# A change to a kernel

A Trainium2 kernel in raw Bass. Each change is traced through the code before it is run; then its result is given, and at the end why.

## The inputs

From the reference program:

~~~python
kernel_name = 'mk_gnn_resnorm_d1_gnn_r8_d41a4d'
_drawn_inputs = setup_inputs
def setup_inputs(seed: int=0):
    np.random.seed(seed)
    _w = jnp.asarray
    def _rec_inputs():
        import jax
        import jax.numpy as jnp
        _gk = jax.random.key(seed)
        x = -0.0001978 + 0.9998 * jax.random.normal(jax.random.fold_in(_gk, 1), (12500, 64), jnp.float32)
        _s = jax.random.randint(jax.random.fold_in(_gk, 2), (100000,), 0, 12500, jnp.int32)
        _d = jax.random.randint(jax.random.fold_in(_gk, 3), (100000,), 0, 12500, jnp.int32)
        _loop = jnp.arange(12500, dtype=jnp.int32)
        src = jnp.concatenate([_s, _d, _loop])
        dst = jnp.concatenate([_d, _s, _loop])
        _o = jnp.argsort(dst, stable=True)
        src = src[_o]
        dst = dst[_o]
        edge_attr_64 = 5.93493e-05 + 1.00006 * jax.random.normal(jax.random.fold_in(_gk, 11), (212500, 64), jnp.float32)
        return (x, src, dst, edge_attr_64)
    x, src, dst, edge_attr_64 = _rec_inputs()
    def _L0_gnn_setup():
        import jax, jax.numpy as jnp
        import numpy as np
        N = 12500
        E = 150000
        D = 64
        def leaky_relu(x, slope=0.2):
            return jnp.where(x >= 0, x, slope * x)
        key = jax.random.key(seed)
        ks = jax.random.split(key, 10)
        indices = jax.random.randint(ks[0], (2, E), 0, N, dtype=jnp.int64)
        features = jax.random.normal(ks[1], (N, D), dtype=jnp.float32)
        e_r = jax.random.normal(ks[2], (E, D), dtype=jnp.float32)
        s = 1.0 / np.sqrt(D)
        W1_w = jax.random.normal(ks[3], (D, D), dtype=jnp.float32) * s
        W1_b = jax.random.normal(ks[4], (D,), dtype=jnp.float32) * s
        W2_w = jax.random.normal(ks[5], (D, D), dtype=jnp.float32) * s
        W2_b = jax.random.normal(ks[6], (D,), dtype=jnp.float32) * s
        Watt_w = jax.random.normal(ks[7], (D, D), dtype=jnp.float32) * s
        Watt_b = jax.random.normal(ks[8], (D,), dtype=jnp.float32) * s
        return {'indices': indices, 'features': features, 'e_r': e_r, 'num_nodes': N, 'W1_w': W1_w, 'W1_b': W1_b, 'W2_w': W2_w, 'W2_b': W2_b, 'Watt_w': Watt_w, 'Watt_b': Watt_b}
    _L0_gnn_all = _L0_gnn_setup()
    _L0_gnn_in = {k: v for k, v in _L0_gnn_all.items() if k in ('W1_w', 'W1_b', 'W2_w', 'W2_b', 'Watt_w', 'Watt_b')}
    del _L0_gnn_all
    return {'x': x, 'src': src, 'dst': dst, 'edge_attr_64': edge_attr_64, 'L0_gnn_W1_w': _L0_gnn_in['W1_w'], 'L0_gnn_W1_b': _L0_gnn_in['W1_b'], 'L0_gnn_W2_w': _L0_gnn_in['W2_w'], 'L0_gnn_W2_b': _L0_gnn_in['W2_b'], 'L0_gnn_Watt_w': _L0_gnn_in['Watt_w'], 'L0_gnn_Watt_b': _L0_gnn_in['Watt_b']}
def setup_inputs(seed=0):
    import zlib
    import numpy as np
    out = dict(_drawn_inputs(seed))
    spreads = {}
    factors = {'L0_gnn_Watt_b': 4.767}
    for name, (base, spread) in spreads.items():
        noise = np.random.default_rng([zlib.crc32(name.encode()), seed]).standard_normal(out[name].shape)
        drawn = base * np.exp(spread * noise) if base else spread * noise
        out[name] = jnp.asarray(drawn.astype(out[name].dtype))
    for name, factor in factors.items():
        out[name] = (out[name] * factor).astype(out[name].dtype)
    return out
~~~

## The kernel

This version passes the check below. Parts that the changes do not touch are left out, as marked.

~~~python
from contextlib import ExitStack
import concourse.bass as bass
from concourse import mybir
ALU = mybir.AluOpType
ACT = mybir.ActivationFunctionType
AX = mybir.AxisListType
F32 = mybir.dt.float32
BF16 = mybir.dt.bfloat16
I32 = mybir.dt.int32
P = 128
MAIN = 16
TAIL = 3
TILES = MAIN + TAIL
CHUNK = 4
SEARCH_ROW = 1700
STEP = 7
MASKED = float(2 ** 100)
LOWEST = -3.0e38
SLOPE = 0.2
EPS_ALPHA = 1e-9
EPS_NORM = 1e-5
def gnn_layer(nc, x, src, dst, edge_attr, w1, b1, w2, b2, watt, batt, out):
    N, D = x.shape
    E, = src.shape
    BLOCKS = (N + P - 1) // P
    LAST_NODES = N - (BLOCKS - 1) * P
    WINDOW = TILES * P
    ROWS = E // SEARCH_ROW
    STEPS = BLOCKS // STEP
    CHUNKS = [range(a, min(a + CHUNK, TILES)) for a in range(0, TILES, CHUNK)]
    NC = len(CHUNKS)
    LOADS = 6
    assert D == 64 and ROWS * SEARCH_ROW == E and STEPS * STEP == BLOCKS
    assert BLOCKS % 2 == 0 and BLOCKS + 1 <= P and ROWS <= P and E >= WINDOW
    with ExitStack() as ctx:
        def sb(name, shape, dt=F32):
            return ctx.enter_context(nc.sbuf_tensor(name, shape, dt))
        def bank(name, dt=F32):
            return ctx.enter_context(nc.psum_tensor(name, [P, 512 * 4 // mybir.dt.size(dt)], dt))
        def sem(name):
            return ctx.enter_context(nc.semaphore(name))
        table = nc.dram_tensor("table", (N, 2 * D), F32, kind="Internal").ap()
        ident = sb("ident", [P, P])
        ident16 = sb("ident16", [P, P], BF16)
        iota_f = sb("iota_f", [P, P])
        iota_i = sb("iota_i", [P, P], I32)
        sel = sb("sel", [3 * TILES, TILES, P], BF16)
# ... lines 48 to 60 left out
        negbig = sb("negbig", [P, 1])
# ... lines 62 to 83 left out
        got = [sb(f"got{q}", [P, TILES, 2 * D]) for q in range(2)]
        base = sb("base", [P, 1])
        dst_rel = [sb(f"dst_rel{q}", [P, TILES]) for q in range(2)]
        hot = [sb(f"hot{q}", [P, TILES, P]) for q in range(2)]
        hotT = [sb(f"hotT{q}", [P, TILES, P], BF16) for q in range(2)]
        mask = [sb(f"mask{q}", [P, TILES, P], BF16) for q in range(2)]
        raw = [sb(f"raw{q}", [P, TILES]) for q in range(2)]
        scaled = sb("scaled", [P, TILES])
        score = sb("score", [P, TILES])
        score3 = sb("score3", [P, TILES, 3], BF16)
        rest1 = sb("rest1", [P, TILES])
        rest2 = sb("rest2", [P, TILES])
        score3T = sb("score3T", [3 * TILES, P], BF16)
# ... lines 97 to 101 left out
        edge_max = sb("edge_max", [P, TILES])
        below_max = sb("below_max", [P, TILES])
        arg = sb("arg", [P, TILES])
        weighted = sb("weighted", [P, TILES, D + 1])
        den = sb("den", [P, 1])
        rden = sb("rden", [P, 1])
# ... lines 108 to 110 left out
        z1 = sb("z1", [P, D])
        z2 = sb("z2", [P, D])
# ... lines 113 to 119 left out
        ps_hotT = [bank(f"ps_hotT{i}") for i in range(2)]
        ps_sc = [bank(f"ps_sc{i}") for i in range(2)]
        ps_acc = bank("ps_acc")
        ps_misc = bank("ps_misc")
        m_sT = ps_misc[:, 0:64]
# ... lines 125 to 131 left out
        pool_c = sem("pool_c")
# ... lines 133 to 150 left out
        hot_built = sem("hot_built")
        hotT_ps = sem("hotT_ps")
        hotT_sb = sem("hotT_sb")
# ... lines 154 to 158 left out
        split_done = sem("split_done")
        sT_ps = sem("sT_ps")
        sT_sb = sem("sT_sb")
        sc_ready = sem("sc_ready")
# ... lines 163 to 165 left out
        arg_done = sem("arg_done")
        exp_done = sem("exp_done")
        weights_done = sem("weights_done")
        summed = sem("summed")
# ... lines 170 to 179 left out
        own = {name: sem(f"dve_{name}") for name in
               ("rel", "base", "scaled", "score", "s0", "r1", "s1", "r2", "nmax", "m0", "q1", "m1", "q2",
                "emax", "bmax", "den", "rden", "z1", "z2", "y", "bn", "aggr")}
        block = ctx.enter_context(nc.Block())
        def pipeline(e, step):
            step(0, 0)
            step(1, 1)
            with e.Fori(1, BLOCKS // 2 - 1) as pair:
                for q in range(2):
                    step(pair * 2 + q, q)
            step(BLOCKS - 2, 0)
            step(BLOCKS - 1, 1)
        def known(b):
            return isinstance(b, int)
        def half(b, q):
            return b // 2 if known(b) else (b - q) // 2
# ... lines 196 to 244 left out
        def _(pool):
            pool.memset(x_sb[:, BLOCKS - 1, :], 0.0).then_inc(pool_c, 1)
            pool.dma_start(table[:, D:2 * D], x).then_inc(x_copied, 16)
            pool.memset(ident[:, :], 0.0).then_inc(pool_c, 1)
            pool.wait_ge(pool_c, 2)
            pool.affine_select(out=ident[:, :], in_=ident[:, :], compare_op=ALU.not_equal, fill=1.0,
                               base=0, pattern=[[-1, P]], channel_multiplier=1).then_inc(pool_c, 1)
            pool.iota(iota_i[:, :], pattern=[[1, P]], base=0, channel_multiplier=0).then_inc(pool_c, 1)
            pool.iota(bound_i[:, :], pattern=[[0, 1]], base=0, channel_multiplier=P).then_inc(pool_c, 1)
            pool.iota(bound_row_i[:, :], pattern=[[P, P]], base=0, channel_multiplier=0).then_inc(pool_c, 1)
            pool.memset(sel[:, :, :], 1.0).then_inc(pool_c, 1)
            pool.wait_ge(pool_c, 7)
            pool.affine_select(out=sel[:, :, :], in_=sel[:, :, :], compare_op=ALU.is_ge, fill=0.0,
                               base=0, pattern=[[-3, TILES], [0, P]], channel_multiplier=1).then_inc(pool_c, 1)
            pool.wait_ge(pool_c, 8)
            pool.affine_select(out=sel[:, :, :], in_=sel[:, :, :], compare_op=ALU.is_ge, fill=0.0,
                               base=2, pattern=[[3, TILES], [0, P]], channel_multiplier=-1).then_inc(pool_c, 1)
            for q in range(2):
                pool.memset(got[q][:, MAIN:TILES, :], 0.0).then_inc(pool_c, 1)
            pool.wait_ge(pool_c, 11)
            pool.wait_ge(row_ready, 1)
            pool.indirect_dma_start(rows_i[0:BLOCKS + 1, :], None, dst.rearrange("(r c) -> r c", r=ROWS),
                                    bass.IndirectOffsetOnAxis(ap=row_idx[0:BLOCKS + 1, :], axis=0),
                                    bounds_check=ROWS - 1, oob_is_err=True).then_inc(rows_got, 16)
            pool.wait_ge(windows_ready, 1)
            pool.wait_ge(x_copied, 16)
            pool.wait_ge(h_out, 16 * (STEPS + 1))
            def gather(b, q):
                pool.wait_ge(loaded[q], (half(b, q) + 1) * (16 * LOADS))
                if not known(b) or b >= 2:
                    pool.wait_ge(weights_done, (b - 1) * NC)
                n = pool.value_load(count_i[0:1, bass.ds(b, 1)] if not known(b) else count_i[0:1, b:b + 1],
                                    min_val=0, max_val=E)
                for c, tiles in enumerate(CHUNKS):
                    for g in tiles:
                        def one():
                            pool.indirect_dma_start(got[q][:, g, :], None, table,
                                                    bass.IndirectOffsetOnAxis(ap=src_i[q][:, g:g + 1], axis=0),
                                                    bounds_check=N - 1, oob_is_err=True)\
                                .then_inc(gathered[q][c], 16)
# ... lines 285 to 290 left out
                                pool.inc_swdge_sem([gathered[q][c]], [16], mode="add")
            pipeline(pool, gather)
        @block.scalar
        def _(act):
# ... lines 295 to 297 left out
            act.wait_ge(first_ps, 1)
            act.activation(first_row[0:1, :], ps_acc[0:1, 128:256], ACT.Copy).then_inc(first_ready, 1)
            with act.Fori(0, STEPS) as s:
                act.wait_ge(xT_ps, s + 1)
                act.activation(xT[:, 0:4, :], ps_hd[0][0:D, :].rearrange("p (b n) -> p b n", n=P), ACT.Copy)
                act.activation(xT[:, 4:STEP, :],
                               ps_hd[1][0:D, 0:(STEP - 4) * P].rearrange("p (b n) -> p b n", n=P),
                               ACT.Copy).then_inc(xT_sb, 1)
            def copy_hot(b, q):
                for c, tiles in enumerate(CHUNKS):
                    act.wait_ge(hotT_ps, b * NC + (c + 1))
                    a, z = tiles[0], tiles[-1] + 1
                    ps = ps_hotT[(q + c) % 2][:, 0:(z - a) * P].rearrange("p (g e) -> p g e", e=P)
                    act.activation(hotT[q][:, a:z, :], ps, ACT.Copy)
                    act.activation(mask[q][:, a:z, :], ps, ACT.Identity, bias=negbig[:, 0:1],
                                   scale=MASKED).then_inc(hotT_sb, 1)
            def tanh(b, q, c):
                a, z = CHUNKS[c][0], CHUNKS[c][-1] + 1
                act.wait_ge(added, b * NC + (c + 1))
                act.activation(edge[q][:, a:z, :], edge[q][:, a:z, :], ACT.Tanh).then_inc(tanh_done, 1)
            def weigh(b, q):
                act.wait_ge(arg_done, b + 1)
                if not known(b) or b >= 1:
                    act.wait_ge(summed, b)
                act.activation(weighted[:, :, D], arg[:, :], ACT.Exp).then_inc(exp_done, 1)
                act.wait_ge(exp_done, b + 1)
                for c, tiles in enumerate(CHUNKS):
                    for g in tiles:
                        last = act.activation(weighted[:, g, 0:D], got[q][:, g, D:2 * D], ACT.Copy,
                                              scale=weighted[:, g, D:D + 1])
                    last.then_inc(weights_done, 1)
            def finish(b):
                act.wait_ge(spT_ps, b + 1)
                act.activation(sum_prodT[:, :], m_spT, ACT.Copy).then_inc(spT_sb, 1)
            def behind(b, q, part):
                if part == 0:
                    act.wait_ge(sT_ps, b + 1)
                    act.activation(score3T[:, :], m_sT.bitcast(BF16)[0:3 * TILES, :], ACT.Copy).then_inc(sT_sb, 1)
                elif part == 1:
                    weigh(b, q)
                else:
                    finish(b)
            copy_hot(0, 0)
            def step(b, q):
                lag = not known(b) or b >= 1
                if lag:
                    behind(b - 1, 1 - q, 0)
                tanh(b, q, 0)
                tanh(b, q, 1)
                tanh(b, q, 2)
                if lag:
                    behind(b - 1, 1 - q, 1)
                tanh(b, q, 3)
                if not known(b) or b + 1 < BLOCKS:
                    copy_hot(b + 1, 1 - q)
                tanh(b, q, 4)
                if lag:
                    behind(b - 1, 1 - q, 2)
            pipeline(act, step)
            for part in range(3):
                behind(BLOCKS - 1, 1, part)
            act.wait_ge(y_done, BLOCKS)
            act.activation(std[:, :], stats[:, :, 1], ACT.Sqrt, bias=eps_col[:, 0:1]).then_inc(std_ready, 1)
        @block.tensor
        def _(pe):
            pe.wait_ge(pool_c, 3)
            pe.wait_ge(w_in, 16 * 6)
            pe.transpose(ps_misc[0:D, 0:D], watt_sb[:, :], ident[0:D, 0:D])
# ... lines 366 to 381 left out
            def project(s):
# ... lines 383 to 385 left out
                for k in range(STEP):
                    last = pe.matmul(ps_sc[1][:, k * D:(k + 1) * D], xT[:, k, :], wattT[:, :],
                                     start=True, stop=True)
                last.then_inc(h_ps, 1)
            for s in range(STEPS):
                transpose_x(s)
                project(s)
            def transpose_hot(b, q):
                for c, tiles in enumerate(CHUNKS):
                    pe.wait_ge(hot_built, b * NC + (c + 1))
                    if not known(b) or b * NC + c >= 2:
                        pe.wait_ge(hotT_sb, b * NC + (c - 1))
                    for k, g in enumerate(tiles):
                        last = pe.transpose(ps_hotT[(q + c) % 2][:, k * P:(k + 1) * P], hot[q][:, g, :], ident[:, :])
                    last.then_inc(hotT_ps, 1)
            def expand(b, q, c):
                if c == 0:
                    pe.wait_ge(hotT_sb, (b + 1) * NC)
                if not known(b) or b * NC + c >= 2:
                    pe.wait_ge(hd_used, b * NC + (c - 1))
                for k, g in enumerate(CHUNKS[c]):
                    for part in range(3):
                        rhs = h3[:, b, part, :] if known(b) else \
                            h3[:, bass.ds(b, 1), part, :].rearrange("p a d -> p (a d)")
                        last = pe.matmul(ps_hd[(q + c) % 2][:, k * D:(k + 1) * D], hotT[q][:, g, :], rhs,
                                         start=(part == 0), stop=(part == 2))
                last.then_inc(hd_ready, 1)
            def transpose_scores(b):
                pe.wait_ge(pool_c, 11)
                pe.wait_ge(split_done, b + 1)
                pe.transpose(m_sT.bitcast(BF16)[0:3 * TILES, :], score3[:, :, :].rearrange("p g s -> p (g s)"),
                             ident16[:, :]).then_inc(sT_ps, 1)
            def spread_scores(b, q):
                pe.wait_ge(sT_sb, b + 1)
                for c, tiles in enumerate(CHUNKS):
                    if not known(b) or b * NC + c >= 2:
                        pe.wait_ge(sc_used, b * NC + (c - 1))
                    for k, g in enumerate(tiles):
                        last = pe.matmul(ps_sc[(q + c) % 2][:, k * P:(k + 1) * P], sel[:, g, :], score3T[:, :],
                                         start=True, stop=True)
                    last.then_inc(sc_ready, 1)
            def spread_max(b, q):
                pe.wait_ge(max_split, b + 1)
                for g in range(TILES):
                    last = pe.matmul(m_max[:, 3 * g:3 * g + 3], hotT[q][:, g, :], max3[:, :],
                                     start=True, stop=True)
                last.then_inc(max_ps, 1)
            def sum_edges(b, q):
                if not known(b) or b >= 1:
                    pe.wait_ge(h_neigh_done, b)
                for c, tiles in enumerate(CHUNKS):
                    pe.wait_ge(weights_done, b * NC + (c + 1))
                    for g in tiles:
                        last = pe.matmul(ps_acc[:, 0:D + 1], hot[q][:, g, :], weighted[:, g, :],
                                         start=(g == 0), stop=(g == TILES - 1))
                last.then_inc(summed, 1)
            def finish(b):
                pe.wait_ge(sp_done, b + 1)
                pe.transpose(m_spT, sum_prod[:, :], ident[:, :]).then_inc(spT_ps, 1)
                pe.wait_ge(spT_sb, b + 1)
                pe.matmul(m_out, sum_prodT[:, :], w12T[:, :], start=True, stop=True).then_inc(out_ps, 1)
            pe.wait_ge(h3_ready, 1)
            transpose_hot(0, 0)
            def step(b, q):
                lag = not known(b) or b >= 1
                expand(b, q, 0)
                if lag:
                    transpose_scores(b - 1)
                    spread_scores(b - 1, 1 - q)
                expand(b, q, 1)
                if lag:
                    spread_max(b - 1, 1 - q)
                expand(b, q, 2)
                expand(b, q, 3)
                if lag:
                    sum_edges(b - 1, 1 - q)
                if not known(b) or b + 1 < BLOCKS:
                    transpose_hot(b + 1, 1 - q)
                expand(b, q, 4)
                if lag:
                    finish(b - 1)
            pipeline(pe, step)
# ... lines 468 to 471 left out
            sum_edges(b, 1)
            finish(b)
        @block.vector
        def _(dve):
            done = [0]
            def link(ins):
                done[0] += 1
                ins.then_inc(dve_c, 1)
                dve.wait_ge(dve_c, done[0])
            dve.memset(ones[:, :], 1.0)
            dve.memset(negbig[:, :], -MASKED)
# ... lines 483 to 485 left out
            dve.wait_ge(pool_c, 11)
            dve.tensor_copy(ident16[:, :], ident[:, :])
            dve.tensor_copy(iota_f[:, :], iota_i[:, :])
# ... lines 489 to 524 left out
            dve.wait_ge(h3_ready, 1)
            def chain(name, ins, count):
                ins.then_inc(own[name], 1)
                dve.wait_ge(own[name], count + 1)
            def build_hot(b, q):
                dve.wait_ge(loaded[q], (half(b, q) + 1) * (16 * LOADS))
                if not known(b) or b >= 2:
                    dve.wait_ge(summed, b - 1)
                chain("rel", dve.tensor_scalar(dst_rel[q][:, :], dst_i[q][:, :], base[:, 0:1], None,
                                               ALU.subtract), b)
                chain("base", dve.tensor_scalar(base[:, :], base[:, :], float(P), None, ALU.add), b)
                for c, tiles in enumerate(CHUNKS):
                    for g in tiles:
                        last = dve.tensor_scalar(hot[q][:, g, :], iota_f[:, :], dst_rel[q][:, g:g + 1], None,
                                                 ALU.is_equal)
                    last.then_inc(hot_built, 1)
            def add(b, q, c):
                a, z = CHUNKS[c][0], CHUNKS[c][-1] + 1
                dve.wait_ge(gathered[q][c], (half(b, q) + 1) * (16 * (z - a)))
                dve.tensor_tensor(edge[q][:, a:z, :], edge[q][:, a:z, :], got[q][:, a:z, 0:D],
                                  ALU.add).then_inc(added, 1)
            def dot(b, q, c):
                a, z = CHUNKS[c][0], CHUNKS[c][-1] + 1
                dve.wait_ge(tanh_done, b * NC + (c + 1))
                dve.wait_ge(hd_ready, b * NC + (c + 1))
                ps = ps_hd[(q + c) % 2][:, 0:(z - a) * D].rearrange("p (g d) -> p g d", d=D)
                dve.tensor_tensor(edge[q][:, a:z, :], edge[q][:, a:z, :], ps, ALU.mult).then_inc(hd_used, 1)
                dve.wait_ge(hd_used, b * NC + (c + 1))
                dve.tensor_reduce(raw[q][:, a:z], edge[q][:, a:z, :], AX.X, ALU.add).then_inc(scored, 1)
            def split_scores(b, q):
                dve.wait_ge(scored, (b + 1) * NC)
                chain("scaled", dve.tensor_scalar(scaled[:, :], raw[q][:, :], D ** -0.5, None, ALU.mult), b)
                chain("score", dve.scalar_tensor_tensor(out=score[:, :], in0=scaled[:, :], scalar=SLOPE,
                                                        in1=scaled[:, :], op0=ALU.mult, op1=ALU.max), b)
                chain("s0", dve.tensor_copy(score3[:, :, 0], score[:, :]), b)
                chain("r1", dve.tensor_tensor(rest1[:, :], score[:, :], score3[:, :, 0], ALU.subtract), b)
                chain("s1", dve.tensor_copy(score3[:, :, 1], rest1[:, :]), b)
                chain("r2", dve.tensor_tensor(rest2[:, :], rest1[:, :], score3[:, :, 1], ALU.subtract), b)
                dve.tensor_copy(score3[:, :, 2], rest2[:, :]).then_inc(split_done, 1)
            def take_max(b, q):
                for c, tiles in enumerate(CHUNKS):
                    n = len(tiles) * P
                    dve.wait_ge(pool_c, 11)
                    dve.wait_ge(sc_ready, b * NC + (c + 1))
                    m = mask[q][:, tiles[0]:tiles[-1] + 1, :].rearrange("p g e -> p (g e)")
                    dve.tensor_tensor_reduce(
                        out=m, in0=ps_sc[(q + c) % 2][:, 0:n], in1=m,
                        scale=1.0, scalar=LOWEST, op0=ALU.add, op1=ALU.max,
                        accum_out=chunk_max[:, c:c + 1]).then_inc(sc_used, 1)
                dve.wait_ge(sc_used, (b + 1) * NC)
                chain("nmax", dve.tensor_reduce(node_max[:, :], chunk_max[:, :], AX.X, ALU.max), b)
                chain("m0", dve.tensor_copy(max3[:, 0:1], node_max[:, :]), b)
                chain("q1", dve.tensor_tensor(mrest1[:, :], node_max[:, :], max3[:, 0:1], ALU.subtract), b)
                chain("m1", dve.tensor_copy(max3[:, 1:2], mrest1[:, :]), b)
                chain("q2", dve.tensor_tensor(mrest2[:, :], mrest1[:, :], max3[:, 1:2], ALU.subtract), b)
                dve.tensor_copy(max3[:, 2:3], mrest2[:, :]).then_inc(max_split, 1)
            def exponents(b):
                dve.wait_ge(max_ps, b + 1)
                chain("emax", dve.tensor_reduce(edge_max[:, :], m_max.rearrange("p (g s) -> p g s", s=3),
                                                AX.X, ALU.add), b)
                chain("bmax", dve.tensor_tensor(below_max[:, :], score[:, :], edge_max[:, :], ALU.subtract), b)
                dve.tensor_scalar(arg[:, :], below_max[:, :], 0.0, None, ALU.min).then_inc(arg_done, 1)
            def at(t, b):
                return t[:, b, :] if known(b) else t[:, bass.ds(b, 1), :].rearrange("p a d -> p (a d)")
            def neighbours(b):
                dve.wait_ge(summed, b + 1)
                chain("den", dve.tensor_scalar(den[:, :], ps_acc[:, D:D + 1], EPS_ALPHA, None, ALU.add), b)
                chain("rden", dve.reciprocal(rden[:, :], den[:, :]), b)
                dve.tensor_scalar(h_neigh[:, :], ps_acc[:, 0:D], rden[:, 0:1], None, ALU.mult)\
                    .then_inc(h_neigh_done, 1)
                dve.wait_ge(h_neigh_done, b + 1)
                dve.tensor_tensor(sum_prod[:, 0:D], h_neigh[:, :], at(x_sb, b), ALU.add)
                dve.tensor_tensor(sum_prod[:, D:2 * D], h_neigh[:, :], at(x_sb, b), ALU.mult).then_inc(sp_done, 1)
            def residual(b):
                dve.wait_ge(out_ps, b + 1)
                chain("z1", dve.tensor_tensor(z1[:, :], m_out, b12[:, :], ALU.add), b)
                chain("z2", dve.scalar_tensor_tensor(out=z2[:, :], in0=z1[:, :], scalar=SLOPE, in1=z1[:, :],
                                                     op0=ALU.mult, op1=ALU.max), b)
                chain("y", dve.tensor_tensor(y_new[:, :], at(x_sb, b), z2[:, :], ALU.add), b)
                dve.tensor_copy(at(y_sb, b), y_new[:, :])
                dve.bn_stats(bn6[:, :], y_new[:, :]).then_inc(own["bn"], 1)
                dve.wait_ge(pool_c, 11)
                dve.wait_ge(own["bn"], b + 1)
                chain("aggr", dve.bn_aggr(mean_var[:, :], bn6[:, :]), b)
                dve.tensor_copy(at(stats, b), mean_var[:, :]).then_inc(y_done, 1)
            build_hot(0, 0)
            def step(b, q):
                lag = not known(b) or b >= 1
                add(b, q, 0)
                if lag:
                    split_scores(b - 1, 1 - q)
                add(b, q, 1)
                dot(b, q, 0)
                if lag:
                    take_max(b - 1, 1 - q)
                add(b, q, 2)
                dot(b, q, 1)
                if lag:
                    exponents(b - 1)
                add(b, q, 3)
                dot(b, q, 2)
                if not known(b) or b + 1 < BLOCKS:
                    build_hot(b + 1, 1 - q)
                dot(b, q, 3)
                if lag:
                    neighbours(b - 1)
                add(b, q, 4)
                dot(b, q, 4)
                if lag:
                    residual(b - 1)
            pipeline(dve, step)
            b = BLOCKS - 1
            split_scores(b, 1)
# ... lines 638 to 648 left out
_INS = ['x', 'src', 'dst', 'edge_attr_64', 'L0_gnn_W1_w', 'L0_gnn_W1_b', 'L0_gnn_W2_w', 'L0_gnn_W2_b',
        'L0_gnn_Watt_w', 'L0_gnn_Watt_b']
def kernel(**inputs):
# ... lines 652 to 656 left out
    for name in _INS:
        a = _np.ascontiguousarray(inputs[name])
        arrays[f"in_{name}"] = a
        args.append(nc.dram_tensor(f"in_{name}", a.shape, mybir.dt.from_np(a.dtype), kind="ExternalInput").ap())
    args.append(nc.dram_tensor("out_0", arrays["in_x"].shape, F32, kind="ExternalOutput").ap())
# ... lines 662 to 665 left out
~~~

## The check

Each version is built for the chip and then run in the instruction-level simulator with its race detector on. The run must end, and the outputs must be finite and agree with the reference within bounds. A version can fail by a data race, a semaphore race, a deadlock, NaN or inf, wrong values, a read of memory that it has not written, or a refusal by the build. The simulator fills memory that was never written with NaN and refuses most reads of bytes that still belong to an earlier tile.

## Change 1, to the kernel above

~~~diff
--- before.py
+++ after.py
@@ -42,9 +42,9 @@
         table = nc.dram_tensor("table", (N, 2 * D), F32, kind="Internal").ap()
         ident = sb("ident", [P, P])
         ident16 = sb("ident16", [P, P], BF16)
-        iota_f = sb("iota_f", [P, P])
+        iota_h = sb("iota_h", [P, P], BF16)
         iota_i = sb("iota_i", [P, P], I32)
-        sel = sb("sel", [3 * TILES, TILES, P], BF16)
+        sel = sb("sel", [TILES, TILES, P])
         x_sb = sb("x_sb", [P, BLOCKS, D])
         y_sb = sb("y_sb", [P, BLOCKS, D])
         h3 = sb("h3", [P, BLOCKS, 3, D], BF16)
@@ -58,7 +58,6 @@
         b1_bc = sb("b1_bc", [P, D])
         b2_bc = sb("b2_bc", [P, D])
         b12 = sb("b12", [P, D])
-        negbig = sb("negbig", [P, 1])
         eps_col = sb("eps_col", [P, 1])
         ones = sb("ones", [P, 1])
         rows_i = sb("rows_i", [P, SEARCH_ROW], I32)
@@ -81,28 +80,24 @@
         src_i = [sb(f"src_i{q}", [P, TILES], I32) for q in range(2)]
         dst_i = [sb(f"dst_i{q}", [P, TILES], I32) for q in range(2)]
         edge = [sb(f"edge{q}", [P, TILES, D]) for q in range(2)]
-        got = [sb(f"got{q}", [P, TILES, 2 * D]) for q in range(2)]
+        got = [sb(f"got{q}", [P, TILES, 2 * D + 1]) for q in range(2)]
         base = sb("base", [P, 1])
         dst_rel = [sb(f"dst_rel{q}", [P, TILES]) for q in range(2)]
-        hot = [sb(f"hot{q}", [P, TILES, P]) for q in range(2)]
+        mask = [sb(f"mask{q}", [P, TILES, P], BF16) for q in range(2)]
+        maskT = [sb(f"maskT{q}", [P, TILES, P], BF16) for q in range(2)]
         hotT = [sb(f"hotT{q}", [P, TILES, P], BF16) for q in range(2)]
-        mask = [sb(f"mask{q}", [P, TILES, P], BF16) for q in range(2)]
         raw = [sb(f"raw{q}", [P, TILES]) for q in range(2)]
         scaled = sb("scaled", [P, TILES])
         score = sb("score", [P, TILES])
-        score3 = sb("score3", [P, TILES, 3], BF16)
-        rest1 = sb("rest1", [P, TILES])
-        rest2 = sb("rest2", [P, TILES])
-        score3T = sb("score3T", [3 * TILES, P], BF16)
+        scoreT = sb("scoreT", [TILES, P])
         chunk_max = sb("chunk_max", [P, NC])
         node_max = sb("node_max", [P, 1])
         max3 = sb("max3", [P, 3], BF16)
         mrest1 = sb("mrest1", [P, 1])
         mrest2 = sb("mrest2", [P, 1])
         edge_max = sb("edge_max", [P, TILES])
-        below_max = sb("below_max", [P, TILES])
         arg = sb("arg", [P, TILES])
-        weighted = sb("weighted", [P, TILES, D + 1])
+        weight = sb("weight", [P, TILES, P])
         den = sb("den", [P, 1])
         rden = sb("rden", [P, 1])
         h_neigh = sb("h_neigh", [P, D])
@@ -117,11 +112,11 @@
         rstd = sb("rstd", [P, BLOCKS])
         xT = sb("xT", [D, STEP, P])
         ps_hd = [bank(f"ps_hd{i}") for i in range(2)]
-        ps_hotT = [bank(f"ps_hotT{i}") for i in range(2)]
+        ps_maskT = [bank(f"ps_maskT{i}", BF16) for i in range(2)]
         ps_sc = [bank(f"ps_sc{i}") for i in range(2)]
         ps_acc = bank("ps_acc")
         ps_misc = bank("ps_misc")
-        m_sT = ps_misc[:, 0:64]
+        m_sT = ps_misc[0:TILES, 384:384 + P]
         m_max = ps_misc[:, 64:64 + 3 * TILES]
         m_spT = ps_misc[:, 128:256]
         m_out = ps_misc[:, 256:256 + D]
@@ -148,15 +143,15 @@
         h3_ready = sem("h3_ready")
         loaded = [sem(f"loaded{q}") for q in range(2)]
         gathered = [[sem(f"gathered{q}_{c}") for c in range(NC)] for q in range(2)]
-        hot_built = sem("hot_built")
-        hotT_ps = sem("hotT_ps")
-        hotT_sb = sem("hotT_sb")
+        mask_built = sem("mask_built")
+        maskT_ps = sem("maskT_ps")
+        maskT_sb = sem("maskT_sb")
         hd_ready = sem("hd_ready")
         hd_used = sem("hd_used")
         added = sem("added")
         tanh_done = sem("tanh_done")
         scored = sem("scored")
-        split_done = sem("split_done")
+        score_done = sem("score_done")
         sT_ps = sem("sT_ps")
         sT_sb = sem("sT_sb")
         sc_ready = sem("sc_ready")
@@ -164,7 +159,6 @@
         max_split = sem("max_split")
         max_ps = sem("max_ps")
         arg_done = sem("arg_done")
-        exp_done = sem("exp_done")
         weights_done = sem("weights_done")
         summed = sem("summed")
         h_neigh_done = sem("h_neigh_done")
@@ -178,8 +172,8 @@
         normed = sem("normed")
         stored = sem("stored")
         own = {name: sem(f"dve_{name}") for name in
-               ("rel", "base", "scaled", "score", "s0", "r1", "s1", "r2", "nmax", "m0", "q1", "m1", "q2",
-                "emax", "bmax", "den", "rden", "z1", "z2", "y", "bn", "aggr")}
+               ("rel", "base", "scaled", "nmax", "m0", "q1", "m1", "q2",
+                "emax", "den", "rden", "z1", "z2", "y", "bn", "aggr")}
         block = ctx.enter_context(nc.Block())
         def pipeline(e, step):
             step(0, 0)
@@ -252,16 +246,13 @@
             pool.iota(iota_i[:, :], pattern=[[1, P]], base=0, channel_multiplier=0).then_inc(pool_c, 1)
             pool.iota(bound_i[:, :], pattern=[[0, 1]], base=0, channel_multiplier=P).then_inc(pool_c, 1)
             pool.iota(bound_row_i[:, :], pattern=[[P, P]], base=0, channel_multiplier=0).then_inc(pool_c, 1)
-            pool.memset(sel[:, :, :], 1.0).then_inc(pool_c, 1)
+            pool.memset(sel[:, :, :], 0.0).then_inc(pool_c, 1)
             pool.wait_ge(pool_c, 7)
-            pool.affine_select(out=sel[:, :, :], in_=sel[:, :, :], compare_op=ALU.is_ge, fill=0.0,
-                               base=0, pattern=[[-3, TILES], [0, P]], channel_multiplier=1).then_inc(pool_c, 1)
-            pool.wait_ge(pool_c, 8)
-            pool.affine_select(out=sel[:, :, :], in_=sel[:, :, :], compare_op=ALU.is_ge, fill=0.0,
-                               base=2, pattern=[[3, TILES], [0, P]], channel_multiplier=-1).then_inc(pool_c, 1)
+            pool.affine_select(out=sel[:, :, :], in_=sel[:, :, :], compare_op=ALU.not_equal, fill=1.0,
+                               base=0, pattern=[[-1, TILES], [0, P]], channel_multiplier=1).then_inc(pool_c, 1)
             for q in range(2):
                 pool.memset(got[q][:, MAIN:TILES, :], 0.0).then_inc(pool_c, 1)
-            pool.wait_ge(pool_c, 11)
+            pool.wait_ge(pool_c, 10)
             pool.wait_ge(row_ready, 1)
             pool.indirect_dma_start(rows_i[0:BLOCKS + 1, :], None, dst.rearrange("(r c) -> r c", r=ROWS),
                                     bass.IndirectOffsetOnAxis(ap=row_idx[0:BLOCKS + 1, :], axis=0),
@@ -271,14 +262,14 @@
             pool.wait_ge(h_out, 16 * (STEPS + 1))
             def gather(b, q):
                 pool.wait_ge(loaded[q], (half(b, q) + 1) * (16 * LOADS))
-                if not known(b) or b >= 2:
-                    pool.wait_ge(weights_done, (b - 1) * NC)
                 n = pool.value_load(count_i[0:1, bass.ds(b, 1)] if not known(b) else count_i[0:1, b:b + 1],
                                     min_val=0, max_val=E)
                 for c, tiles in enumerate(CHUNKS):
+                    if not known(b) or b >= 2:
+                        pool.wait_ge(summed, (b - 2) * NC + (c + 1))
                     for g in tiles:
                         def one():
-                            pool.indirect_dma_start(got[q][:, g, :], None, table,
+                            pool.indirect_dma_start(got[q][:, g, 0:2 * D], None, table,
                                                     bass.IndirectOffsetOnAxis(ap=src_i[q][:, g:g + 1], axis=0),
                                                     bounds_check=N - 1, oob_is_err=True)\
                                 .then_inc(gathered[q][c], 16)
@@ -303,59 +294,59 @@
                 act.activation(xT[:, 4:STEP, :],
                                ps_hd[1][0:D, 0:(STEP - 4) * P].rearrange("p (b n) -> p b n", n=P),
                                ACT.Copy).then_inc(xT_sb, 1)
-            def copy_hot(b, q):
+            def copy_mask(b, q):
                 for c, tiles in enumerate(CHUNKS):
-                    act.wait_ge(hotT_ps, b * NC + (c + 1))
+                    act.wait_ge(maskT_ps, b * NC + (c + 1))
                     a, z = tiles[0], tiles[-1] + 1
-                    ps = ps_hotT[(q + c) % 2][:, 0:(z - a) * P].rearrange("p (g e) -> p g e", e=P)
-                    act.activation(hotT[q][:, a:z, :], ps, ACT.Copy)
-                    act.activation(mask[q][:, a:z, :], ps, ACT.Identity, bias=negbig[:, 0:1],
-                                   scale=MASKED).then_inc(hotT_sb, 1)
+                    ps = ps_maskT[(q + c) % 2][:, 0:(z - a) * P].rearrange("p (g e) -> p g e", e=P)
+                    act.activation(maskT[q][:, a:z, :], ps, ACT.Copy)
+                    act.activation(hotT[q][:, a:z, :], ps, ACT.Copy, bias=1.0,
+                                   scale=1.0 / MASKED).then_inc(maskT_sb, 1)
             def tanh(b, q, c):
                 a, z = CHUNKS[c][0], CHUNKS[c][-1] + 1
                 act.wait_ge(added, b * NC + (c + 1))
                 act.activation(edge[q][:, a:z, :], edge[q][:, a:z, :], ACT.Tanh).then_inc(tanh_done, 1)
-            def weigh(b, q):
-                act.wait_ge(arg_done, b + 1)
+            def weigh(b, q, c):
+                if c == 0:
+                    act.wait_ge(arg_done, b + 1)
                 if not known(b) or b >= 1:
-                    act.wait_ge(summed, b)
-                act.activation(weighted[:, :, D], arg[:, :], ACT.Exp).then_inc(exp_done, 1)
-                act.wait_ge(exp_done, b + 1)
-                for c, tiles in enumerate(CHUNKS):
-                    for g in tiles:
-                        last = act.activation(weighted[:, g, 0:D], got[q][:, g, D:2 * D], ACT.Copy,
-                                              scale=weighted[:, g, D:D + 1])
-                    last.then_inc(weights_done, 1)
+                    act.wait_ge(summed, (b - 1) * NC + (c + 1))
+                for g in CHUNKS[c]:
+                    last = act.activation(weight[:, g, :], mask[q][:, g, :], ACT.Exp, bias=arg[:, g:g + 1])
+                last.then_inc(weights_done, 1)
+            def copy_scores(b):
+                act.wait_ge(sT_ps, b + 1)
+                act.activation(scoreT[:, :], m_sT, ACT.Copy).then_inc(sT_sb, 1)
             def finish(b):
                 act.wait_ge(spT_ps, b + 1)
                 act.activation(sum_prodT[:, :], m_spT, ACT.Copy).then_inc(spT_sb, 1)
-            def behind(b, q, part):
-                if part == 0:
-                    act.wait_ge(sT_ps, b + 1)
-                    act.activation(score3T[:, :], m_sT.bitcast(BF16)[0:3 * TILES, :], ACT.Copy).then_inc(sT_sb, 1)
-                elif part == 1:
-                    weigh(b, q)
-                else:
-                    finish(b)
-            copy_hot(0, 0)
+            copy_mask(0, 0)
             def step(b, q):
                 lag = not known(b) or b >= 1
                 if lag:
-                    behind(b - 1, 1 - q, 0)
+                    copy_scores(b - 1)
                 tanh(b, q, 0)
+                if lag:
+                    weigh(b - 1, 1 - q, 0)
+                    weigh(b - 1, 1 - q, 1)
                 tanh(b, q, 1)
+                if lag:
+                    weigh(b - 1, 1 - q, 2)
+                    weigh(b - 1, 1 - q, 3)
                 tanh(b, q, 2)
                 if lag:
-                    behind(b - 1, 1 - q, 1)
+                    weigh(b - 1, 1 - q, 4)
                 tanh(b, q, 3)
                 if not known(b) or b + 1 < BLOCKS:
-                    copy_hot(b + 1, 1 - q)
+                    copy_mask(b + 1, 1 - q)
+                if lag:
+                    finish(b - 1)
                 tanh(b, q, 4)
-                if lag:
-                    behind(b - 1, 1 - q, 2)
             pipeline(act, step)
-            for part in range(3):
-                behind(BLOCKS - 1, 1, part)
+            copy_scores(BLOCKS - 1)
+            for c in range(NC):
+                weigh(BLOCKS - 1, 1, c)
+            finish(BLOCKS - 1)
             act.wait_ge(y_done, BLOCKS)
             act.activation(std[:, :], stats[:, :, 1], ACT.Sqrt, bias=eps_col[:, 0:1]).then_inc(std_ready, 1)
         @block.tensor
@@ -390,17 +381,18 @@
             for s in range(STEPS):
                 transpose_x(s)
                 project(s)
-            def transpose_hot(b, q):
+            def transpose_mask(b, q):
                 for c, tiles in enumerate(CHUNKS):
-                    pe.wait_ge(hot_built, b * NC + (c + 1))
+                    pe.wait_ge(mask_built, b * NC + (c + 1))
                     if not known(b) or b * NC + c >= 2:
-                        pe.wait_ge(hotT_sb, b * NC + (c - 1))
+                        pe.wait_ge(maskT_sb, b * NC + (c - 1))
                     for k, g in enumerate(tiles):
-                        last = pe.transpose(ps_hotT[(q + c) % 2][:, k * P:(k + 1) * P], hot[q][:, g, :], ident[:, :])
-                    last.then_inc(hotT_ps, 1)
+                        last = pe.transpose(ps_maskT[(q + c) % 2][:, k * P:(k + 1) * P], mask[q][:, g, :],
+                                            ident16[:, :])
+                    last.then_inc(maskT_ps, 1)
             def expand(b, q, c):
                 if c == 0:
-                    pe.wait_ge(hotT_sb, (b + 1) * NC)
+                    pe.wait_ge(maskT_sb, (b + 1) * NC)
                 if not known(b) or b * NC + c >= 2:
                     pe.wait_ge(hd_used, b * NC + (c - 1))
                 for k, g in enumerate(CHUNKS[c]):
@@ -411,17 +403,16 @@
                                          start=(part == 0), stop=(part == 2))
                 last.then_inc(hd_ready, 1)
             def transpose_scores(b):
-                pe.wait_ge(pool_c, 11)
-                pe.wait_ge(split_done, b + 1)
-                pe.transpose(m_sT.bitcast(BF16)[0:3 * TILES, :], score3[:, :, :].rearrange("p g s -> p (g s)"),
-                             ident16[:, :]).then_inc(sT_ps, 1)
+                pe.wait_ge(pool_c, 10)
+                pe.wait_ge(score_done, b + 1)
+                pe.transpose(m_sT, score[:, :], ident[:, :]).then_inc(sT_ps, 1)
             def spread_scores(b, q):
                 pe.wait_ge(sT_sb, b + 1)
                 for c, tiles in enumerate(CHUNKS):
                     if not known(b) or b * NC + c >= 2:
                         pe.wait_ge(sc_used, b * NC + (c - 1))
                     for k, g in enumerate(tiles):
-                        last = pe.matmul(ps_sc[(q + c) % 2][:, k * P:(k + 1) * P], sel[:, g, :], score3T[:, :],
+                        last = pe.matmul(ps_sc[(q + c) % 2][:, k * P:(k + 1) * P], sel[:, g, :], scoreT[:, :],
                                          start=True, stop=True)
                     last.then_inc(sc_ready, 1)
             def spread_max(b, q):
@@ -430,46 +421,51 @@
                     last = pe.matmul(m_max[:, 3 * g:3 * g + 3], hotT[q][:, g, :], max3[:, :],
                                      start=True, stop=True)
                 last.then_inc(max_ps, 1)
-            def sum_edges(b, q):
-                if not known(b) or b >= 1:
+            def sum_edges(b, q, c):
+                if c == 0 and (not known(b) or b >= 1):
                     pe.wait_ge(h_neigh_done, b)
-                for c, tiles in enumerate(CHUNKS):
-                    pe.wait_ge(weights_done, b * NC + (c + 1))
-                    for g in tiles:
-                        last = pe.matmul(ps_acc[:, 0:D + 1], hot[q][:, g, :], weighted[:, g, :],
-                                         start=(g == 0), stop=(g == TILES - 1))
+                pe.wait_ge(weights_done, b * NC + (c + 1))
+                for g in CHUNKS[c]:
+                    last = pe.matmul(ps_acc[:, 0:D + 1], weight[:, g, :], got[q][:, g, D:2 * D + 1],
+                                     start=(g == 0), stop=(g == TILES - 1))
                 last.then_inc(summed, 1)
             def finish(b):
                 pe.wait_ge(sp_done, b + 1)
                 pe.transpose(m_spT, sum_prod[:, :], ident[:, :]).then_inc(spT_ps, 1)
                 pe.wait_ge(spT_sb, b + 1)
                 pe.matmul(m_out, sum_prodT[:, :], w12T[:, :], start=True, stop=True).then_inc(out_ps, 1)
+            transpose_mask(0, 0)
             pe.wait_ge(h3_ready, 1)
-            transpose_hot(0, 0)
             def step(b, q):
                 lag = not known(b) or b >= 1
                 expand(b, q, 0)
                 if lag:
                     transpose_scores(b - 1)
                     spread_scores(b - 1, 1 - q)
+                    spread_max(b - 1, 1 - q)
                 expand(b, q, 1)
                 if lag:
-                    spread_max(b - 1, 1 - q)
+                    sum_edges(b - 1, 1 - q, 0)
+                    sum_edges(b - 1, 1 - q, 1)
                 expand(b, q, 2)
+                if lag:
+                    sum_edges(b - 1, 1 - q, 2)
+                    sum_edges(b - 1, 1 - q, 3)
                 expand(b, q, 3)
                 if lag:
-                    sum_edges(b - 1, 1 - q)
+                    sum_edges(b - 1, 1 - q, 4)
                 if not known(b) or b + 1 < BLOCKS:
-                    transpose_hot(b + 1, 1 - q)
+                    transpose_mask(b + 1, 1 - q)
+                if lag:
+                    finish(b - 1)
                 expand(b, q, 4)
-                if lag:
-                    finish(b - 1)
             pipeline(pe, step)
             b = BLOCKS - 1
             transpose_scores(b)
             spread_scores(b, 1)
             spread_max(b, 1)
-            sum_edges(b, 1)
+            for c in range(NC):
+                sum_edges(b, 1, c)
             finish(b)
         @block.vector
         def _(dve):
@@ -479,13 +475,14 @@
                 ins.then_inc(dve_c, 1)
                 dve.wait_ge(dve_c, done[0])
             dve.memset(ones[:, :], 1.0)
-            dve.memset(negbig[:, :], -MASKED)
+            dve.memset(got[0][:, :, 2 * D:2 * D + 1], 1.0)
+            dve.memset(got[1][:, :, 2 * D:2 * D + 1], 1.0)
             dve.memset(eps_col[:, :], EPS_NORM)
             dve.memset(first[:, :], 0.0)
             link(dve.memset(base[:, :], 0.0))
-            dve.wait_ge(pool_c, 11)
+            dve.wait_ge(pool_c, 10)
             dve.tensor_copy(ident16[:, :], ident[:, :])
-            dve.tensor_copy(iota_f[:, :], iota_i[:, :])
+            dve.tensor_copy(iota_h[:, :], iota_i[:, :])
             dve.tensor_copy(bound[:, :], bound_i[:, :])
             link(dve.tensor_copy(bound_row[:, :], bound_row_i[:, :]))
             dve.wait_ge(rows_in, 16)
@@ -526,18 +523,18 @@
             def chain(name, ins, count):
                 ins.then_inc(own[name], 1)
                 dve.wait_ge(own[name], count + 1)
-            def build_hot(b, q):
+            def build_mask(b, q):
                 dve.wait_ge(loaded[q], (half(b, q) + 1) * (16 * LOADS))
                 if not known(b) or b >= 2:
-                    dve.wait_ge(summed, b - 1)
+                    dve.wait_ge(weights_done, (b - 1) * NC)
                 chain("rel", dve.tensor_scalar(dst_rel[q][:, :], dst_i[q][:, :], base[:, 0:1], None,
                                                ALU.subtract), b)
                 chain("base", dve.tensor_scalar(base[:, :], base[:, :], float(P), None, ALU.add), b)
                 for c, tiles in enumerate(CHUNKS):
                     for g in tiles:
-                        last = dve.tensor_scalar(hot[q][:, g, :], iota_f[:, :], dst_rel[q][:, g:g + 1], None,
-                                                 ALU.is_equal)
-                    last.then_inc(hot_built, 1)
+                        last = dve.tensor_scalar(mask[q][:, g, :], iota_h[:, :], dst_rel[q][:, g:g + 1],
+                                                 -MASKED, ALU.not_equal, ALU.mult)
+                    last.then_inc(mask_built, 1)
             def add(b, q, c):
                 a, z = CHUNKS[c][0], CHUNKS[c][-1] + 1
                 dve.wait_ge(gathered[q][c], (half(b, q) + 1) * (16 * (z - a)))
@@ -551,22 +548,20 @@
                 dve.tensor_tensor(edge[q][:, a:z, :], edge[q][:, a:z, :], ps, ALU.mult).then_inc(hd_used, 1)
                 dve.wait_ge(hd_used, b * NC + (c + 1))
                 dve.tensor_reduce(raw[q][:, a:z], edge[q][:, a:z, :], AX.X, ALU.add).then_inc(scored, 1)
-            def split_scores(b, q):
+            def scale_scores(b, q):
                 dve.wait_ge(scored, (b + 1) * NC)
                 chain("scaled", dve.tensor_scalar(scaled[:, :], raw[q][:, :], D ** -0.5, None, ALU.mult), b)
-                chain("score", dve.scalar_tensor_tensor(out=score[:, :], in0=scaled[:, :], scalar=SLOPE,
-                                                        in1=scaled[:, :], op0=ALU.mult, op1=ALU.max), b)
-                chain("s0", dve.tensor_copy(score3[:, :, 0], score[:, :]), b)
-                chain("r1", dve.tensor_tensor(rest1[:, :], score[:, :], score3[:, :, 0], ALU.subtract), b)
-                chain("s1", dve.tensor_copy(score3[:, :, 1], rest1[:, :]), b)
-                chain("r2", dve.tensor_tensor(rest2[:, :], rest1[:, :], score3[:, :, 1], ALU.subtract), b)
-                dve.tensor_copy(score3[:, :, 2], rest2[:, :]).then_inc(split_done, 1)
+                dve.scalar_tensor_tensor(out=score[:, :], in0=scaled[:, :], scalar=SLOPE,
+                                         in1=scaled[:, :], op0=ALU.mult, op1=ALU.max).then_inc(score_done, 1)
             def take_max(b, q):
                 for c, tiles in enumerate(CHUNKS):
                     n = len(tiles) * P
-                    dve.wait_ge(pool_c, 11)
-                    dve.wait_ge(sc_ready, b * NC + (c + 1))
-                    m = mask[q][:, tiles[0]:tiles[-1] + 1, :].rearrange("p g e -> p (g e)")
+                    spread = b * NC + (c + 1)
+                    if not known(b):
+                        spread = dve.snap(spread)
+                    dve.wait_ge(pool_c, 10)
+                    dve.wait_ge(sc_ready, spread)
+                    m = maskT[q][:, tiles[0]:tiles[-1] + 1, :].rearrange("p g e -> p (g e)")
                     dve.tensor_tensor_reduce(
                         out=m, in0=ps_sc[(q + c) % 2][:, 0:n], in1=m,
                         scale=1.0, scalar=LOWEST, op0=ALU.add, op1=ALU.max,
@@ -582,12 +577,11 @@
                 dve.wait_ge(max_ps, b + 1)
                 chain("emax", dve.tensor_reduce(edge_max[:, :], m_max.rearrange("p (g s) -> p g s", s=3),
                                                 AX.X, ALU.add), b)
-                chain("bmax", dve.tensor_tensor(below_max[:, :], score[:, :], edge_max[:, :], ALU.subtract), b)
-                dve.tensor_scalar(arg[:, :], below_max[:, :], 0.0, None, ALU.min).then_inc(arg_done, 1)
+                dve.tensor_tensor(arg[:, :], score[:, :], edge_max[:, :], ALU.subtract).then_inc(arg_done, 1)
             def at(t, b):
                 return t[:, b, :] if known(b) else t[:, bass.ds(b, 1), :].rearrange("p a d -> p (a d)")
             def neighbours(b):
-                dve.wait_ge(summed, b + 1)
+                dve.wait_ge(summed, (b + 1) * NC)
                 chain("den", dve.tensor_scalar(den[:, :], ps_acc[:, D:D + 1], EPS_ALPHA, None, ALU.add), b)
                 chain("rden", dve.reciprocal(rden[:, :], den[:, :]), b)
                 dve.tensor_scalar(h_neigh[:, :], ps_acc[:, 0:D], rden[:, 0:1], None, ALU.mult)\
@@ -603,38 +597,35 @@
                 chain("y", dve.tensor_tensor(y_new[:, :], at(x_sb, b), z2[:, :], ALU.add), b)
                 dve.tensor_copy(at(y_sb, b), y_new[:, :])
                 dve.bn_stats(bn6[:, :], y_new[:, :]).then_inc(own["bn"], 1)
-                dve.wait_ge(pool_c, 11)
+                dve.wait_ge(pool_c, 10)
                 dve.wait_ge(own["bn"], b + 1)
                 chain("aggr", dve.bn_aggr(mean_var[:, :], bn6[:, :]), b)
                 dve.tensor_copy(at(stats, b), mean_var[:, :]).then_inc(y_done, 1)
-            build_hot(0, 0)
+            build_mask(0, 0)
             def step(b, q):
                 lag = not known(b) or b >= 1
+                if lag:
+                    scale_scores(b - 1, 1 - q)
                 add(b, q, 0)
                 if lag:
-                    split_scores(b - 1, 1 - q)
-                add(b, q, 1)
+                    take_max(b - 1, 1 - q)
                 dot(b, q, 0)
                 if lag:
-                    take_max(b - 1, 1 - q)
-                add(b, q, 2)
-                dot(b, q, 1)
-                if lag:
                     exponents(b - 1)
-                add(b, q, 3)
-                dot(b, q, 2)
+                for c in (1, 2, 3):
+                    add(b, q, c)
+                    dot(b, q, c)
                 if not known(b) or b + 1 < BLOCKS:
-                    build_hot(b + 1, 1 - q)
-                dot(b, q, 3)
+                    build_mask(b + 1, 1 - q)
                 if lag:
                     neighbours(b - 1)
                 add(b, q, 4)
+                if lag:
+                    residual(b - 1)
                 dot(b, q, 4)
-                if lag:
-                    residual(b - 1)
             pipeline(dve, step)
             b = BLOCKS - 1
-            split_scores(b, 1)
+            scale_scores(b, 1)
             take_max(b, 1)
             exponents(b)
             neighbours(b)
~~~

### Trace

**Step 1, the hunks in order.**
- `iota_f` becomes bf16 `iota_h`; `sel` becomes fp32 `[TILES, TILES, P]`; `negbig` goes.
- `got[q]` grows from `2 * D` to `2 * D + 1` columns. `hot` goes, `mask` is built directly in bf16, `maskT` is new, `hotT` stays. `score3`, `rest1`, `rest2`, `score3T`, `below_max` go; `scoreT` is new. `weighted` becomes `weight [P, TILES, P]`.
- PSUM: `ps_maskT` is bf16; `m_sT` moves to `ps_misc[0:TILES, 384:512]`.
- Semaphores: `mask_built`, `maskT_ps`, `maskT_sb`, `score_done` replace old names; `exp_done` goes; `summed` now counts NC per block.
- Pool: one `affine_select` fewer, `pool_c` total 10; gather waits on `summed` per chunk and writes columns `0:2 * D`.
- ACT: `copy_mask`, per-chunk `weigh`, `copy_scores`, a new order.
- PE: `transpose_mask`, fp32 score transpose and spread, per-chunk `sum_edges`, a new order.
- DVE: two memsets of `got` column `2 * D`, `build_mask`, `scale_scores`, a snapped wait value, no `min`, a new order.

**Step 2, space and shapes.** `sel` adds 4864 bytes per partition, `maskT` 9728, `weight` 4788, `scoreT` against `score3T` 256, `got` 152; `hot` frees 19456, and the other removals free about 600. The sum falls slightly. A `ps_maskT` bank holds 1024 bf16 and four tiles use 512. `m_sT` takes columns 384 to 511, clear of `m_max` (64..120), `m_spT` (128..255) and `m_out` (256..319).

**Step 3, `pool_c`.** The increments are x_sb 1, ident memset 2, ident select 3, three iotas 4 to 6, sel memset 7, sel select 8, two got memsets 9 and 10. `wait_ge(pool_c, 7)` precedes the sel select, and the later waits ask for 10. The counts agree.

**Step 4, who writes the new column of `got`?** DVE runs at its start:
`dve.memset(got[0][:, :, 2 * D:2 * D + 1], 1.0)` and the same for `got[1]`.
These cover tiles 0..18, column 128. Pool still runs
`pool.memset(got[q][:, MAIN:TILES, :], 0.0).then_inc(pool_c, 1)`.
The last index is a full slice, and the tensor now has 129 columns, so Pool writes tiles 16, 17 and 18, columns 0..128. Both engines therefore write column 128 of those three tiles, in both slots, on all partitions. Pool writes 0.0 and DVE writes 1.0.

**Step 5, is there an order between them?** On DVE, only `dve.memset(ones...)` stands before the two memsets. The first wait after them is `link(dve.memset(base...))`, on DVE's own `dve_c`; `dve.wait_ge(pool_c, 10)` comes later. DVE thus does not wait for Pool first. On Pool, the waits before the got memsets are `pool_c` 2 and 7, both raised by Pool alone. `row_ready` is waited on after the got memsets. Neither direction has an edge, and the engines have independent instruction streams, so these are unordered writes to the same bytes. The hunk that adds the DVE lines shows every instruction from `ones` to `wait_ge(pool_c, 10)`, so no unseen line orders them.

**Step 6, what value would survive?** Pool issues a DMA, several memsets, iotas and selects before its got memsets, so its zeros would probably land last. Then column 128 is 0 in tiles 16..18. `sum_edges` uses `got[q][:, g, D:2 * D + 1]`, so the denominator in `ps_acc[:, D:D + 1]` would lose the tail edges, while the numerator keeps them. Gather writes only `0:2 * D` and never restores the column. Wrong values would follow for blocks reaching into the tail, but they come after the unordered writes.

**Step 7, mask arithmetic.** `build_mask` gives 0 on a match and -2^100 elsewhere, both exact in bf16. The transpose has bf16 input, identity and PSUM output. `hotT` is scale 2^-100 plus 1, giving 1 or 0. `weight` is exp(mask + arg): exp(arg) or 0. For an edge outside the block, `edge_max` is 0 and all its weights are 0. Without `min`, arg can exceed 0 only by rounding. For empty nodes of the last block the maximum is -2^100, finite, and multiplied by 0 in `spread_max`.

**Step 8, reuse of `mask` and `maskT`.** `build_mask(b+1)` waits for `weights_done >= b * NC`, thus all of `weigh(b-1)`. For b=2's build the value is 5. ACT had waited for `maskT_ps` of that block before those weighings, so the PE reads are covered too. `copy_mask(b+1)` waits on PE's `maskT_ps`, issued after `spread_max(b-1)`, which waited for `max_split` from `take_max(b-1)`. The matmuls of PE complete in program order by the Trainium skill's TensorE page. Both reuses are ordered.

**Step 9, reuse of `got`, `weight`, `arg`.** Gather of b=2, c=0 waits `summed >= 1`, and c=4 waits 5; those sums come after every add of block 0 through `arg_done`. `weigh(b, c)` waits for `summed >= (b-1)*5 + c+1`, so `weight` chunk c is free. `exponents(b)` waits `max_ps`, which PE raises after `sum_edges(b-1, 4)` waited on all weights, closing `arg`. The load waits are left out, and no claim is made on them.

**Step 10, cycles.** In a middle step b, DVE scales b-1, adds 0, takes the max; PE expands 0, then spreads scores and max. `exponents` gets `max_ps`, ACT weighs 0 to 4 around tanh 1 and 2, PE sums. `build_mask(b+1)` needs weigh 4, which stands before tanh 3. `neighbours` needs sum 4, which needs no later DVE work beyond dots already issued. `residual` precedes `dot(b, 4)`; its `out_ps` comes from PE `finish`, placed before `expand(b, 4)`. No cycle appears, and the tail runs the same sequence.

**Step 11, weighing.** The certain fault is the overlap of Pool's zero memset and DVE's ones memset on column 128 of tiles 16..18. It is unordered on every schedule and sits at kernel start, before any wrong denominator can be formed. The forecast is a data race, with wrong values as the consequence behind it.

Verdict before the run: it fails with a data race (chance of passing: 4 in 100).

### Result

The version failed with a data race.

~~~text
RaceCondition: Single-core race (core 0)
WRITE(got0) without proper synchronization with prior op WRITE(got0) which is DVE instruction #2, but this WRITE is only synchronized with DVE instructions through #0.
Prior Instruction I-2645 : DVE Memset out=[dt.float32@got0_set+128:[[2451, 128], [129, 19]]] mode=Const constant=1065353216 
Current Instruction I-317 :  PL Memset out=[dt.float32@got0_set+2064:[[2451, 128], [1, 387]]] mode=Const constant=0  update:S[pool_c]++1
~~~

## Trying a fix

Steps 4 and 5 found this fault. The prior write is DVE's memset at offset 128, step 129, 19 tiles, constant 1.0; the current write is Pool's 387 elements from 2064, three whole 129-column rows. Pool should write only the gathered columns, in both slots.

~~~diff
--- before.py
+++ after.py
@@ -252,5 +252,5 @@
                                base=0, pattern=[[-1, TILES], [0, P]], channel_multiplier=1).then_inc(pool_c, 1)
             for q in range(2):
-                pool.memset(got[q][:, MAIN:TILES, :], 0.0).then_inc(pool_c, 1)
+                pool.memset(got[q][:, MAIN:TILES, 0:2 * D], 0.0).then_inc(pool_c, 1)
             pool.wait_ge(pool_c, 10)
             pool.wait_ge(row_ready, 1)
~~~

Pool's zeros now end at column 127 of each tail tile and the ones of DVE occupy column 128 alone, so neither order matters and the denominator keeps its tail edges. The gather also stops at column 127. The `pool_c` total stays 10 and no space is added. The remaining risks are a detector that judges strided writes by their outer range, and a fault in the reordered pipeline hidden so far; steps 8 to 10 find none. Chance of passing: 86 in 100.

The patched version passed the check.

The pass confirms that with `0:2 * D` Pool and DVE write disjoint bytes, so their order no longer matters, and that strided neighbours do not trip the detector. The patch cures the fault, adds no wait and gives up nothing of the change. The loop over `q` mends both slots, and the printed lines show no other place to mend. The patched version was not run on a chip.

## Why change 1 failed

The deciding rule is in the Trainium skill's architecture overview: the engines run in parallel, and only a semaphore orders one against another. Before the change the same full slice was harmless, because `got[q]` had 128 columns and DVE wrote no ones into it. A chip is exposed as well (not run): if the zeros land last, the denominator loses the tail edges.

The trace in hindsight. Steps 4 and 5 decided it. For an edge outside the block step 7 gives `edge_max` 0, so `arg` is the score itself; the -2^100 in `mask` still drives its exp to 0. Step 6's "would probably land last" is a guess about timing. The space and semaphore counts hold on recount. Step 9 leaves the load waits open. The patched version passed with everything but this memset unchanged, so in the simulator the reuse and the cycles of steps 8 to 10 raised no fault, and the wrong denominator of step 6 is absent.

To carry over. When a change widens a buffer and gives the new column to another engine, recheck every full-slice `:` access to that buffer. Either it keeps to its own columns, or a wait must order it with the new writer, in the direction that leaves the right value.
